# A change to a kernel

A Trainium2 kernel in Tile for eight cores. Each change is traced through the code before it is run; then its result is given, and at the end why.

## The inputs

From the reference program:

~~~python
kernel_name = 'mk_seq_postln_d1_jaxref_r4_a90ee1'
~~~

The reference program's inputs, by name, type and shape, before any split over the cores:

~~~text
L0_attn_x: bfloat16 [1, 4096, 512]
L0_attn_Wq: bfloat16 [2048, 512]
L0_attn_Wk: bfloat16 [512, 512]
L0_attn_Wv: bfloat16 [512, 512]
L0_attn_Wo: bfloat16 [512, 2048]
L0_ffn_SU_ug: bfloat16 [512]
L0_ffn_SU_dp: bfloat16 [2048]
L0_ffn_Wscale_ug: bfloat16 [4096]
L0_ffn_Wscale_dp: bfloat16 [512]
L0_ffn_W_up: bfloat16 [2048, 512]
L0_ffn_W_gate: bfloat16 [2048, 512]
L0_ffn_W_down: bfloat16 [512, 2048]
~~~

## The kernel

This version passes the check below.

~~~python
import numpy as np
import ml_dtypes
import concourse.bass as bass
import concourse.tile as tile
from concourse.libnrt import PhysicalAddress, get_dma_mask_from_physical, logical_to_physical_core_id
from concourse import mybir
BF = mybir.dt.bfloat16
F32 = mybir.dt.float32
ALU = mybir.AluOpType
ACT = mybir.ActivationFunctionType
ALL = ("core_a", "core_b", "hbm")
GROUP = [list(range(8))]
def input_shard_spec():
    return {
        "L0_attn_x": (None, ALL, None),
        "L0_attn_Wq": (ALL, None),
        "L0_attn_Wo": (None, ALL),
        "L0_ffn_Wscale_dp": (ALL,),
        "L0_ffn_W_up": (ALL, None),
        "L0_ffn_W_gate": (ALL, None),
        "L0_ffn_W_down": (ALL, None),
    }
def _hadamard(n):
    h = np.array([[1.0]])
    while h.shape[0] < n:
        h = np.block([[h, h], [h, -h]])
    return h
def _tables():
    bf = ml_dtypes.bfloat16
    ident = np.eye(128)
    h128 = _hadamard(128)
    t4 = np.kron(np.eye(32), _hadamard(4))
    t16 = np.kron(np.eye(8), _hadamard(16))
    kk = np.arange(128)
    mask = np.tile((kk[:, None] <= kk[None, :]).astype(np.float64), (1, 4))
    consts = np.concatenate([ident, h128, t4, t16, mask], axis=1).astype(bf)
    inv = 1.0 / 10000.0 ** (np.arange(0, 128, 2, dtype=np.float32) / 128)
    ang = np.arange(4096, dtype=np.float32)[:, None] * inv.astype(np.float32)
    cos = np.concatenate([np.cos(ang), np.cos(ang)], 1).T
    sin = np.concatenate([-np.sin(ang), np.sin(ang)], 1).T
    rope = np.stack([cos, sin], 1).reshape(128, 2, 8, 512).transpose(2, 0, 1, 3)
    rope = np.ascontiguousarray(rope).astype(bf)
    pre = np.zeros((8, 128, 7, 128))
    for r in range(8):
        for s in range(r):
            pre[r, :, s, :] = np.eye(128)
    return consts, rope, pre.astype(bf)
def kernel(tc, ins, outs):
    nc = tc.nc
    out = outs[0]
    consts_np, rope_np, pre_np = _tables()
    d_const = nc.inline_tensor(consts_np, "k_consts")
    d_rope = nc.inline_tensor(rope_np, "k_rope")
    d_pre = nc.inline_tensor(pre_np, "k_pre")
    pid = nc.sync.partition_id()
    x = ins["L0_attn_x"]
    EPS = 1e-6
    LN_EPS = 1e-5
    ET = mybir.EngineType
    ALL_ENG = {ET.PE, ET.SP, ET.Activation, ET.DVE, ET.Pool}
    def after(inst, *deps, sync=True):
        cls = mybir.DependencyClass.Sync if sync else mybir.DependencyClass.NoSync
        for d in deps:
            tc.add_manual_dep(
                inst.ins, d.ins.name, mybir.DependencyInfo(cls, mybir.DependencyReason.DATA), reason="order"
            )
    from contextlib import ExitStack
    with ExitStack() as st:
        P = st.enter_context(tc.sbuf_pool(name="per", bufs=1))
        W2 = st.enter_context(tc.sbuf_pool(name="tmp", bufs=2))
        A3 = st.enter_context(tc.sbuf_pool(name="att", bufs=3))
        PS = st.enter_context(tc.psum_pool(name="ps", bufs=4))
        PS2 = st.enter_context(tc.psum_pool(name="ps2", bufs=2))
        def ptile(shape, dt, name):
            return P.tile(shape, dt, name=name)
        ident_t = ptile([128, 128], BF, "ident")
        consts = ptile([128, 896], BF, "consts")
        rope = ptile([128, 2, 512], BF, "rope")
        preI = ptile([128, 7, 128], BF, "preI")
        x_nat = ptile([128, 4, 512], BF, "x_nat")
        xT = ptile([128, 4, 512], BF, "xT")
        kfT = ptile([128, 4, 512], BF, "kfT")
        va = ptile([128, 4, 4, 130], BF, "va")
        Sj = ptile([128, 4, 4, 130], BF, "Sj")
        s_tot = ptile([128, 520], BF, "s_tot")
        kf = ptile([128, 4, 4, 128], BF, "kf")
        x1 = kf[:].rearrange("p a b c -> p a (b c)")
        x1T = xT
        neghalf = ptile([128, 1], F32, "neghalf")
        WQ = ptile([128, 8, 1024], BF, "WQ")
        WO = ptile([128, 8, 1024], BF, "WO")
        WUG = ptile([128, 8, 2048], BF, "WUG")
        WD = ptile([128, 8, 1024], BF, "WD")
        S_all = ptile([128, 8, 520], BF, "S_all")
        kvw = ptile([128, 16, 512], BF, "kvw")
        Yv = [WQ[:, :, 0:512], WQ[:, :, 512:1024], kvw[:, 0:8, :], kvw[:, 8:16, :]]
        nat52 = ptile([64, 128], BF, "nat52")
        fsc = ptile([128, 52], F32, "fsc")
        fcg = ptile([128, 16], F32, "fcg")
        fcu = ptile([128, 16], F32, "fcu")
        fsu = ptile([128, 4], F32, "fsu")
        q_cm = st.enter_context(ExitStack())
        N = q_cm.enter_context(tc.sbuf_pool(name="nat", bufs=1))
        QT = q_cm.enter_context(tc.sbuf_pool(name="qtmp", bufs=4))
        wk_nat, wv_nat, wkT, wvT = (kvw[:, 4 * i : 4 * i + 4, :] for i in range(4))
        wq_nat = N.tile([128, 2, 512], BF, name="wq_nat")
        shq = N.tile([128, 1024], BF, name="shq")
        wo_nat = N.tile([128, 4, 256], BF, name="wo_nat")
        wu_nat = N.tile([128, 8, 128], BF, name="wu_nat")
        wg_nat = N.tile([128, 8, 128], BF, name="wg_nat")
        wd_nat = wq_nat[:].rearrange("p a (b c) -> p (a b) c", b=4)
        sho = shq
        shug = N.tile([128, 2048], BF, name="shug")
        shd = wo_nat[:].rearrange("p a b -> p (a b)")
        wdr = N.tile([128, 64], BF, name="wdr")
        cc = st.enter_context(
            tc.collective(
                replica_groups=GROUP,
                shared_outs=[t[:] for t in (WQ, WO, WUG, WD, S_all, kvw)],
                sems=9,
            )
        )
        sems = list(cc.sems)
        def gather(dst, src, sem, dep=()):
            inc = cc.remote_dma_broadcast_einops(dst, src, remote_sem=sem, repeat="R p f -> S p R f")
            for d in dep:
                after(cc.last_trigger, d)
            cc.wait_inc(sem, inc, acquire=[dst])
            return cc.last_trigger
        wsc = ins["L0_ffn_Wscale_ug"]
        def flat_p(ap):
            return ap.rearrange("(c p) -> c p", p=128)
        nc.scalar.dma_start(out=ident_t[:], in_=d_const[:, 0:128])
        xv = x[0].rearrange("(j p) f -> p j f", p=128)
        for h in range(2):
            nc.sync.dma_start(out=x_nat[:, 2 * h : 2 * h + 2, :], in_=xv[:, 2 * h : 2 * h + 2, :])
        nc.sync.dma_start(out=wk_nat, in_=ins["L0_attn_Wk"].rearrange("(j p) f -> p j f", p=128))
        nc.sync.dma_start(out=wq_nat[:], in_=ins["L0_attn_Wq"].rearrange("(j p) f -> p j f", p=128))
        nc.sync.dma_start(out=wv_nat, in_=ins["L0_attn_Wv"].rearrange("(j p) f -> p j f", p=128))
        nc.sync.dma_start(out=rope[:], in_=d_rope[bass.ds(pid, 1)].rearrange("o p t f -> (o p) t f"))
        def load_fold(t, n):
            flat = ins[n].rearrange("a (c p) -> (a c) p", p=128)
            nc.sync.dma_start(out=t, in_=flat.rearrange("(g q) p -> q g p", q=128))
        def load_late(i):
            if i == 1:
                nc.sync.dma_start(out=wo_nat[:], in_=ins["L0_attn_Wo"].rearrange("(j p) f -> p j f", p=128))
                nc.sync.dma_start(out=consts[:], in_=d_const[:, 128:1024])
                load_fold(wd_nat, "L0_ffn_W_down")
            elif i == 2:
                nc.sync.dma_start(out=preI[:], in_=d_pre[bass.ds(pid, 1)].rearrange("o p s e -> (o p) s e"))
                nc.sync.dma_start(
                    out=wdr[:], in_=ins["L0_ffn_Wscale_dp"][:].unsqueeze(0).broadcast_to([128, 64])
                )
            elif i == 3:
                load_fold(wu_nat[:], "L0_ffn_W_up")
            elif i == 4:
                load_fold(wg_nat[:], "L0_ffn_W_gate")
            elif i == 5:
                nc.sync.dma_start(out=nat52[0:32, :], in_=flat_p(wsc[:]))
                nc.sync.dma_start(out=nat52[32:48, :], in_=flat_p(ins["L0_ffn_SU_dp"][:]))
                nc.sync.dma_start(out=nat52[48:52, :], in_=flat_p(ins["L0_ffn_SU_ug"][:]))
        ident = ident_t[:]
        h128 = consts[:, 0:128]
        t4 = consts[:, 128:256]
        t16 = consts[:, 256:384]
        mask = consts[:, 384:896]
        cos = rope[:, 0, :]
        sin = rope[:, 1, :]
        nc.gpsimd.memset(va[:, :, :, 128:130], 1.0)
        nc.gpsimd.memset(neghalf[:], -0.5)
        def mm():
            return PS.tile([128, 512], F32, name="mm")
        def transpose_to(dst, blocks, eng):
            pt = PS.tile([128, 1024], BF, name="mm")
            for i, b in enumerate(blocks):
                nc.tensor.transpose(pt[:, i * 128 : (i + 1) * 128], b, ident)
            src = pt[:, : 128 * len(blocks)]
            if len(dst.shape) == 3:
                src = src.rearrange("p (a b) -> p a b", a=dst.shape[1])
            return nc.vector.tensor_copy(dst, src) if eng == "v" else nc.scalar.copy(dst, src)
        st.enter_context(tc.manual_schedule(engines=ALL_ENG))
        def to_t(src, dst):
            for half in range(2):
                js = (2 * half, 2 * half + 1)
                transpose_to(
                    dst[:, :, half * 256 : (half + 1) * 256],
                    [src[:, j, k * 128 : (k + 1) * 128] for k in range(4) for j in js],
                    "sv"[half],
                )
        to_t(x_nat, xT)
        to_t(wk_nat, wkT)
        for half in range(2):
            transpose_to(
                shq[:].rearrange("p (k r) -> p k r", k=4)[:, 2 * half : 2 * half + 2, :],
                [wq_nat[:, j, k * 128 : (k + 1) * 128] for k in (2 * half, 2 * half + 1) for j in range(2)],
                "sv"[half],
            )
        wq_inc = cc.remote_dma_broadcast_einops(
            WQ[:, :, 0:768], shq[:, 0:768], remote_sem=sems[0], repeat="R p f -> S p R f"
        )
        qf = ptile([128, 16, 512], BF, "qf")
        cb = cos.unsqueeze(1).broadcast_to([128, 2, 512])
        sb = sin.unsqueeze(1).broadcast_to([128, 2, 512])
        late_i = [0]
        feat = []
        def send_wq_rest(dep):
            inc = cc.remote_dma_broadcast_einops(
                WQ[:, :, 768:1024], shq[:, 768:1024], remote_sem=sems[0], repeat="R p f -> S p R f"
            )
            after(cc.last_trigger, dep)
            cc.wait_inc(sems[0], wq_inc + inc, acquire=[WQ[:]])
        def stage_a(hook=None):
            g = len(feat)
            raw = QT.tile([128, 2, 512], BF, name="raw")
            for i in range(2):
                ps = mm()
                for k in range(4):
                    if g < 2:
                        w = wkT[:, k, (2 * g + i) * 128 : (2 * g + i + 1) * 128]
                    else:
                        w = WQ[:, g - 2, :].rearrange("p (k r) -> p k r", k=4)[:, k, i * 128 : (i + 1) * 128]
                    nc.tensor.matmul(ps[:], w, xT[:, k, :], start=(k == 0), stop=(k == 3))
                cp = nc.scalar.copy(raw[:, i, :], ps[:])
                if hook is not None:
                    hook(i)
            t1 = QT.tile([128, 2, 512], BF, name="t1")
            rot = QT.tile([128, 2, 512], BF, name="rot")
            nc.sync.dma_start(out=rot[0:64], in_=raw[64:128])
            swap = nc.sync.dma_start(out=rot[64:128], in_=raw[0:64])
            if g == 0:
                send_wq_rest(cp)
            load_late(late_i[0])
            late_i[0] += 1
            if g in POOL_COS:
                nc.gpsimd.tensor_tensor(t1[:], raw[:], cb, ALU.mult)
            feat.append((raw, t1, rot))
            born.append(now[0])
            return swap
        POOL_COS = (1, 2, 4, 6, 8)
        now = [0]
        born = []
        def tick():
            now[0] += 1
            for g, b in enumerate(born):
                age = now[0] - b
                if age == 2:
                    stage_b(g)
                elif age == 3:
                    stage_e(g)
                elif age == 4:
                    stage_c(g)
        def stage_b(g):
            raw, t1, rot = feat[g]
            if g not in POOL_COS:
                nc.vector.tensor_tensor(t1[:], raw[:], cb, ALU.mult)
            nc.vector.tensor_tensor(rot[:], rot[:], sb, ALU.mult)
            nc.vector.tensor_tensor(t1[:], t1[:], rot[:], ALU.add)
        def stage_e(g):
            raw, t1, rot = feat[g]
            nc.scalar.activation(rot[:], t1[:], ACT.Exp)
            nc.gpsimd.tensor_scalar(raw[:], t1[:], 1.0, 1.0, ALU.mult, ALU.add)
        def stage_c(g):
            raw, t1, rot = feat[g]
            dst = kfT[:, 2 * g : 2 * g + 2, :] if g < 2 else qf[:, 2 * g - 4 : 2 * g - 2, :]
            nc.vector.tensor_scalar(rot[:], rot[:], 1.0, None, ALU.min)
            nc.vector.tensor_tensor(dst, rot[:], raw[:], ALU.max)
        def fold_a(w_nat, tm, half):
            p1 = mm()
            for g in range(4):
                nc.tensor.matmul(p1[:, g * 128 : (g + 1) * 128], w_nat[:, half * 4 + g, :], tm, start=True, stop=True)
            m = W2.tile([128, 512], BF, name="foldm")
            nc.scalar.copy(m[:], p1[:])
            return m
        def fold_b(m, evac, half):
            p2 = mm()
            nc.tensor.matmul(p2[:], h128, m[:], start=True, stop=True)
            evac(half, p2)
        def evac_ug(which):
            def f(half, p2):
                o = shug[:].rearrange("p (w c r) -> p w c r", w=2, c=4)[:, which, :, half * 128 : (half + 1) * 128]
                nc.scalar.copy(o, p2[:].rearrange("p (r c) -> p c r", c=4))
            return f
        def evac_d(half, p2):
            o = shd.rearrange("p (c o) -> p c o", c=16)[:, :, half * 32 : (half + 1) * 32]
            wr = wdr[:, half * 32 : (half + 1) * 32].unsqueeze(1).broadcast_to([128, 16, 32])
            nc.vector.tensor_tensor(o, p2[:].rearrange("p (o c) -> p c o", c=16), wr, ALU.mult)
        folds = [(wd_nat, t16, evac_d, h) for h in range(2)]
        folds += [(wu_nat, t4, evac_ug(0), h) for h in range(2)]
        folds += [(wg_nat, t4, evac_ug(1), h) for h in range(2)]
        prev = []
        def fold(n):
            for _ in range(n):
                cur = None
                if folds:
                    w, tm, ev, h = folds.pop(0)
                    cur = (fold_a(w, tm, h), ev, h)
                if prev:
                    fold_b(*prev.pop())
                if cur is not None:
                    prev.append(cur)
        def transp_kf(jj):
            transpose_to(
                kf[:, 2 * jj : 2 * jj + 2, :, :].rearrange("p a b c -> p (a b c)"),
                [kfT[:, kv, j * 128 : (j + 1) * 128] for j in (2 * jj, 2 * jj + 1) for kv in range(4)],
                "sv"[jj],
            )
        stp = PS2.tile([128, 2, 512], F32, name="num")
        def local_state(j):
            for kv in range(4):
                nc.tensor.matmul(
                    stp[:, kv // 2, (kv % 2) * 256 : (kv % 2) * 256 + 130],
                    kf[:, j, kv, :],
                    va[:, j, kv, :],
                    start=(j == 0 and kv % 2 == 0),
                    stop=True,
                    skip_group_check=True,
                )
            sv = stp[:].rearrange("p b (t w) -> p (b t) w", w=256)[:, :, 0:130]
            if j < 3:
                nc.scalar.copy(Sj[:, j + 1], sv)
            else:
                nc.vector.tensor_copy(s_tot[:].rearrange("p (a b) -> p a b", a=4), sv)
        def v_proj(js):
            for j in js:
                ps = mm()
                for k in range(4):
                    nc.tensor.matmul(ps[:], xT[:, k, j * 128 : (j + 1) * 128], wvT[:, k, :], start=(k == 0), stop=(k == 3))
                nc.scalar.copy(va[:, j, :, 0:128], ps[:].rearrange("p (a b) -> p a b", a=4))
        def send_s():
            inc = cc.remote_dma_broadcast_einops(S_all[:], s_tot[:], remote_sem=sems[1], repeat="R p f -> S p R f")
            cc.wait_inc(sems[1], inc, acquire=[S_all[:]])
        wo_inc = []
        def send_wo(n=1):
            q = len(wo_inc) * 256
            wo_inc.append(
                cc.remote_dma_broadcast_einops(
                    WO[:, :, q : q + 256], sho[:, q : q + 256], remote_sem=sems[2], repeat="R p f -> S p R f"
                )
            )
            if len(wo_inc) == 4:
                cc.wait_inc(sems[2], sum(wo_inc), acquire=[WO[:]])
        def ffn_scales():
            pt = PS.tile([128, 1024], BF, name="mm")
            nc.tensor.transpose(pt[:, 0:52], nat52[0:52, :], ident[0:52, 0:52])
            nc.vector.tensor_copy(fsc[:], pt[:, 0:52])
            nc.gpsimd.tensor_scalar(fcg[:], fsc[:, 16:32], 0.5, 1.0, ALU.mult, ALU.mult)
            nc.gpsimd.tensor_tensor(fcu[:], fsc[:, 0:16], fsc[:, 16:32], ALU.mult)
            nc.gpsimd.tensor_tensor(fcu[:], fcu[:], fsc[:, 32:48], ALU.mult)
            nc.gpsimd.tensor_scalar(fcu[:], fcu[:], float(0.5 / np.sqrt(2048.0)), 1.0, ALU.mult, ALU.mult)
            nc.gpsimd.tensor_scalar(fsu[:], fsc[:, 48:52], float(1.0 / np.sqrt(512.0)), 1.0, ALU.mult, ALU.mult)
        def prefix():
            pp = PS2.tile([128, 2, 512], F32, name="num")
            for b in range(2):
                for r in range(7):
                    nc.tensor.matmul(
                        pp[:, b, 0:260],
                        preI[:, r, :],
                        S_all[:, r, b * 260 : (b + 1) * 260],
                        start=(r == 0),
                        stop=(r == 6),
                    )
            nc.scalar.copy(Sj[:, 0].rearrange("p (b a) w -> p b (a w)", b=2), pp[:, :, 0:260])
        def add_prefix():
            for j in range(1, 4):
                nc.gpsimd.tensor_tensor(Sj[:, j], Sj[:, 0], Sj[:, j], ALU.add)
        stage_a()
        to_t(wv_nat, wvT)
        tick()
        stage_a()
        tick()
        v_proj((0, 1))
        tick()
        v_proj((2, 3))
        tick()
        stage_a()
        tick()
        stage_a()
        transpose_to(
            sho[:].rearrange("p (c o) -> p c o", c=2),
            [wo_nat[:, j, c * 128 : (c + 1) * 128] for c in range(2) for j in range(4)],
            "s",
        )
        tick()
        transp_kf(0)
        transp_kf(1)
        stage_a(hook=lambda i: local_state(i))
        tick()
        stage_a(hook=lambda i: local_state(2 + i))
        send_s()
        tick()
        stage_a()
        send_wo()
        tick()
        stage_a()
        send_wo()
        tick()
        def layernorm(ps, res, dst):
            s = W2.tile([128, 512], F32, name="ln_s")
            nc.vector.tensor_tensor(s[:], ps[:], res, ALU.add)
            rs2 = W2.tile([128, 1], F32, name="ln_rs2")
            mv = W2.tile([128, 2], F32, name="ln_mv")
            def stats():
                bs = W2.tile([128, 6], F32, name="ln_bs")
                nc.vector.bn_stats(bs[:], s[:])
                nc.vector.bn_aggr(mv[:], bs[:])
                rs = W2.tile([128, 1], F32, name="ln_rs")
                nc.vector.tensor_scalar(rs[:], mv[:, 1:2], LN_EPS, None, ALU.add)
                nc.gpsimd.tensor_tensor(rs2[:], rs[:], neghalf[:], ALU.pow)
            def finish():
                nc.vector.tensor_scalar(dst, s[:], mv[:, 0:1], rs2[:], ALU.subtract, ALU.mult)
            return [stats, finish]
        st_sc, st_num, st_nT, st_po = {}, {}, {}, {}
        def tsl(j):
            return slice(j * 128, (j + 1) * 128)
        def step_s(u):
            j, kv = divmod(u, 4)
            ps = mm()
            nc.tensor.matmul(ps[:], kfT[:, kv, tsl(j)], qf[:, 4 * kv : 4 * kv + 4, tsl(j)], start=True, stop=True)
            sc = A3.tile([128, 4, 128], BF, name="sc")
            nc.vector.tensor_tensor(sc[:].rearrange("p a b -> p (a b)"), ps[:], mask, ALU.mult)
            st_sc[u] = sc
        def step_n(u):
            j, kv = divmod(u, 4)
            sc = st_sc.pop(u)
            num = PS2.tile([128, 2, 512], F32, name="num")
            for i in range(4):
                o = num[:, i // 2, (i % 2) * 256 : (i % 2) * 256 + 129]
                nc.tensor.matmul(
                    o, qf[:, 4 * kv + i, tsl(j)], Sj[:, j, kv, 0:129], start=True, stop=False, skip_group_check=True
                )
                nc.tensor.matmul(o, sc[:, i, :], va[:, j, kv, 0:129], start=False, stop=True, skip_group_check=True)
            nv = num[:].rearrange("p b (t w) -> p (b t) w", w=256)
            rd = A3.tile([128, 4, 1], F32, name="rd")
            nc.vector.tensor_scalar(rd[:], nv[:, :, 128:129], EPS, None, ALU.add)
            rd2 = A3.tile([128, 4, 1], F32, name="rd2")
            nc.vector.reciprocal(rd2[:], rd[:])
            nm = A3.tile([128, 4, 128], BF, name="nm")
            if kv % 2:
                nc.vector.tensor_tensor(nm[:], nv[:, :, 0:128], rd2[:].broadcast_to([128, 4, 128]), ALU.mult)
            else:
                for i in range(4):
                    nc.scalar.activation(nm[:, i, :], nv[:, i, 0:128], ACT.Copy, scale=rd2[:, i, :])
            st_num[u] = nm
        def step_t(u):
            nm = st_num.pop(u)
            nT = A3.tile([128, 4, 128], BF, name="nT")
            transpose_to(nT[:].rearrange("p a b -> p (a b)"), [nm[:, i, :] for i in range(4)], "s")
            st_nT[u] = nT
        def step_w(u):
            j, kv = divmod(u, 4)
            nT = st_nT.pop(u)
            if kv == 0:
                st_po[j] = mm()
            po = st_po[j]
            for i in range(4):
                h = 4 * kv + i
                nc.tensor.matmul(
                    po[:],
                    nT[:, i, :],
                    WO[:, h // 2, (h % 2) * 512 : (h % 2 + 1) * 512],
                    start=(h == 0),
                    stop=(h == 15),
                )
            if kv == 3:
                return layernorm(po, x_nat[:, j, :], x1[:, j, :])
            return []
        def step_x(j):
            pt = PS.tile([128, 8, 128], BF, name="mm")
            for k in range(4):
                nc.tensor.transpose(pt[:, k, 0:128], x1[:, j, k * 128 : (k + 1) * 128], ident)
            nc.vector.tensor_tensor(
                x1T[:, :, tsl(j)], pt[:, 0:4, :], fsu[:].unsqueeze(2).broadcast_to([128, 4, 128]), ALU.mult
            )
        hT = qf
        def gate_up(half, R):
            hs = slice(half * 256, (half + 1) * 256)
            wr = WUG[:, R, :].rearrange("p (w c r) -> p w c r", w=2, c=4)
            if R % 2:
                gu = [mm()[:].rearrange("p (b t) -> p b t", b=2) for _ in range(2)]
            else:
                gp = PS2.tile([128, 2, 2, 256], F32, name="num")
                gu = [gp[:, 0], gp[:, 1]]
            for which in (1, 0):
                for b in range(2):
                    for k in range(4):
                        nc.tensor.matmul(
                            gu[1 - which][:, b, :],
                            wr[:, which, k, b * 128 : (b + 1) * 128],
                            x1T[:, k, hs],
                            start=(k == 0),
                            stop=(k == 3),
                            skip_group_check=True,
                        )
            th = QT.tile([128, 2, 256], F32, name="t1")
            for b in range(2):
                nc.scalar.activation(
                    th[:, b, :], gu[0][:, b, :], ACT.Tanh, scale=fcg[:, 2 * R + b : 2 * R + b + 1]
                )
            sg = QT.tile([128, 1024], BF, name="raw")[:, 0:512].rearrange("p (a b) -> p a b", a=2)
            nc.vector.scalar_tensor_tensor(sg, th[:], 1.0, gu[0], ALU.add, ALU.mult)
            for b in range(2):
                nc.vector.scalar_tensor_tensor(
                    hT[:, 2 * R + b, hs],
                    gu[1][:, b, :],
                    fcu[:, 2 * R + b : 2 * R + b + 1],
                    sg[:, b, :],
                    ALU.mult,
                    ALU.mult,
                )
        def route(arm, rank):
            phys = logical_to_physical_core_id(arm.logical - arm.logical % 8 + rank, arm.node_id_4)
            return PhysicalAddress.from_phys(phys, node_id=arm.node_id_4), phys
        def send_to_rank0(dst, src, sem):
            for arm in tc.SwitchCoreId([ET.Pool]):
                me = arm.logical % 8
                pa, phys = route(arm, 0)
                cc.remote_dma(
                    dst[:, me, :],
                    src,
                    remote_sem=sem,
                    pid=pa.pnc,
                    routing_id=pa.rid,
                    dma_engine_mask=get_dma_mask_from_physical(int(arm) % 128, phys),
                )
                if me == 0:
                    total = 0
                    for r in range(8):
                        _, other = route(arm, r)
                        total += get_dma_mask_from_physical(other, phys).bit_count()
                    cc.wait_inc(sem, total, acquire=[dst])
        def down(j):
            pd = mm()
            for c in range(16):
                nc.tensor.matmul(
                    pd[:], hT[:, c, tsl(j)], WD[:, :, c * 64 : (c + 1) * 64], start=(c == 0), stop=(c == 15)
                )
            y = QT.tile([128, 1024], BF, name="rot")[:, 0:512]
            stats, ln = layernorm(pd, x1[:, j, :], y)
            def fin():
                ln()
                if j < 2:
                    inc = cc.remote_dma_broadcast_einops(Yv[j], y, remote_sem=sems[5 + j], repeat="R p f -> S p R f")
                    cc.wait_inc(sems[5 + j], inc, acquire=[Yv[j]])
                else:
                    send_to_rank0(Yv[j], y, sems[5 + j])
                ov = out[0].rearrange("(r j p) f -> j r p f", r=8, j=4)[j]
                nc.sync.dma_start(out=ov.rearrange("r p f -> p r f"), in_=Yv[j])
            return stats, fin
        todo = []
        nfold = [0]
        done = set()
        def do(what):
            if what in done:
                return
            done.add(what)
            k, u = what
            if not 0 <= u < 16:
                return
            if k == "S":
                step_s(u)
            elif k == "N":
                step_n(u)
            elif k == "T":
                step_t(u)
            elif k == "W":
                todo.extend(step_w(u))
        def do_fold():
            fold(1)
            nfold[0] += 1
            if nfold[0] == 3:
                gather(WD[:], shd, sems[4])
            elif nfold[0] == 7:
                gather(WUG[:], shug[:], sems[3])
        prefix()
        stage_a()
        send_wo()
        do(("S", 0))
        tick()
        stage_a()
        send_wo()
        do(("N", 0))
        do(("S", 1))
        tick()
        do(("T", 0))
        do(("N", 1))
        do_fold()
        tick()
        do(("W", 0))
        do(("S", 2))
        do_fold()
        do(("T", 1))
        tick()
        add_prefix()
        do(("N", 2))
        do(("W", 1))
        do_fold()
        tick()
        do(("S", 3))
        do_fold()
        do(("T", 2))
        ffn_scales()
        for u in range(4, 16 + 5):
            do(("S", u))
            do(("N", u - 2))
            if todo:
                todo.pop(0)()
            do(("T", u - 4))
            do(("W", u - 5))
            if nfold[0] < 7:
                do_fold()
            if u >= 11 and (u - 11) % 4 == 0:
                step_x((u - 11) // 4)
            if u == 20:
                todo.pop(0)()
            if u >= 16:
                gate_up(0, u - 16)
        todo.pop(0)()
        gate_up(0, 5)
        gate_up(0, 6)
        step_x(3)
        gate_up(0, 7)
        gate_up(1, 0)
        gate_up(1, 1)
        stats, fin = down(0)
        gate_up(1, 2)
        stats()
        gate_up(1, 3)
        fin()
        stats, fin = down(1)
        gate_up(1, 4)
        stats()
        gate_up(1, 5)
        fin()
        gate_up(1, 6)
        gate_up(1, 7)
        for j in (2, 3):
            stats, fin = down(j)
            stats()
            fin()
~~~

## The check

Each version is built for the chip and then run in the instruction-level simulator with its race detector on. The run must end, and the outputs must be finite and agree with the reference within bounds. A version can fail by a data race, a semaphore race, a deadlock, NaN or inf, wrong values, a read of memory that it has not written, or a refusal by the build. The simulator fills memory that was never written with NaN and refuses most reads of bytes that still belong to an earlier tile. Tile gives a tile its slot at its first write; tiles of one tag take their slots in the order in which the code first writes them, while other ready work may be reordered; a deadlock over slots is found when the kernel is built. The race detector takes semaphore waits and drains, with what follows from them, as order. Queue order serves between TensorE's matmuls and transposes, except in the row-tile case below; on another engine it does not order a compute instruction's write after an earlier compute instruction's read, whatever the distance. It also counts as data races, when nothing orders them, two engines on one PSUM bank and 32-partition quadrant, reads included; two matmuls from different row tiles of one tiling mode into one bank and quadrant; and two Pool instructions in which different Q7 cores both read or both write the same 16 partitions, the cores being counted from each operand's start partition. A wait on an engine's compute instruction covers its earlier compute instructions. Most reads of SBUF or PSUM bytes last written under another tensor's name are refused, padding included.

## Change 1, to the kernel above

~~~diff
--- before.py
+++ after.py
@@ -130,32 +130,33 @@
         wsc = ins["L0_ffn_Wscale_ug"]
         def flat_p(ap):
             return ap.rearrange("(c p) -> c p", p=128)
-        nc.scalar.dma_start(out=ident_t[:], in_=d_const[:, 0:128])
-        xv = x[0].rearrange("(j p) f -> p j f", p=128)
-        for h in range(2):
-            nc.sync.dma_start(out=x_nat[:, 2 * h : 2 * h + 2, :], in_=xv[:, 2 * h : 2 * h + 2, :])
-        nc.sync.dma_start(out=wk_nat, in_=ins["L0_attn_Wk"].rearrange("(j p) f -> p j f", p=128))
-        nc.sync.dma_start(out=wq_nat[:], in_=ins["L0_attn_Wq"].rearrange("(j p) f -> p j f", p=128))
-        nc.sync.dma_start(out=wv_nat, in_=ins["L0_attn_Wv"].rearrange("(j p) f -> p j f", p=128))
+        nc.sync.dma_start(out=ident_t[:], in_=d_const[:, 0:128])
+        nc.scalar.dma_start(out=wq_nat[:], in_=ins["L0_attn_Wq"].rearrange("(j p) f -> p j f", p=128))
+        nc.sync.dma_start(out=x_nat[:], in_=x[0].rearrange("(j p) f -> p j f", p=128))
+        nc.scalar.dma_start(out=wk_nat, in_=ins["L0_attn_Wk"].rearrange("(j p) f -> p j f", p=128))
         nc.sync.dma_start(out=rope[:], in_=d_rope[bass.ds(pid, 1)].rearrange("o p t f -> (o p) t f"))
+        def load_wv():
+            return nc.sync.dma_start(out=wv_nat, in_=ins["L0_attn_Wv"].rearrange("(j p) f -> p j f", p=128))
         def load_fold(t, n):
             flat = ins[n].rearrange("a (c p) -> (a c) p", p=128)
             nc.sync.dma_start(out=t, in_=flat.rearrange("(g q) p -> q g p", q=128))
         def load_late(i):
             if i == 1:
+                load_wv()
+            elif i == 2:
                 nc.sync.dma_start(out=wo_nat[:], in_=ins["L0_attn_Wo"].rearrange("(j p) f -> p j f", p=128))
                 nc.sync.dma_start(out=consts[:], in_=d_const[:, 128:1024])
-                load_fold(wd_nat, "L0_ffn_W_down")
-            elif i == 2:
+            elif i == 3:
                 nc.sync.dma_start(out=preI[:], in_=d_pre[bass.ds(pid, 1)].rearrange("o p s e -> (o p) s e"))
                 nc.sync.dma_start(
                     out=wdr[:], in_=ins["L0_ffn_Wscale_dp"][:].unsqueeze(0).broadcast_to([128, 64])
                 )
-            elif i == 3:
+            elif i == 4:
+                load_fold(wd_nat, "L0_ffn_W_down")
+            elif i == 5:
                 load_fold(wu_nat[:], "L0_ffn_W_up")
-            elif i == 4:
+            elif i == 6:
                 load_fold(wg_nat[:], "L0_ffn_W_gate")
-            elif i == 5:
                 nc.sync.dma_start(out=nat52[0:32, :], in_=flat_p(wsc[:]))
                 nc.sync.dma_start(out=nat52[32:48, :], in_=flat_p(ins["L0_ffn_SU_dp"][:]))
                 nc.sync.dma_start(out=nat52[48:52, :], in_=flat_p(ins["L0_ffn_SU_ug"][:]))
@@ -175,40 +176,34 @@
             for i, b in enumerate(blocks):
                 nc.tensor.transpose(pt[:, i * 128 : (i + 1) * 128], b, ident)
             src = pt[:, : 128 * len(blocks)]
-            if len(dst.shape) == 3:
-                src = src.rearrange("p (a b) -> p a b", a=dst.shape[1])
             return nc.vector.tensor_copy(dst, src) if eng == "v" else nc.scalar.copy(dst, src)
         st.enter_context(tc.manual_schedule(engines=ALL_ENG))
-        def to_t(src, dst):
-            for half in range(2):
-                js = (2 * half, 2 * half + 1)
-                transpose_to(
-                    dst[:, :, half * 256 : (half + 1) * 256],
-                    [src[:, j, k * 128 : (k + 1) * 128] for k in range(4) for j in js],
-                    "sv"[half],
-                )
-        to_t(x_nat, xT)
-        to_t(wk_nat, wkT)
         for half in range(2):
             transpose_to(
                 shq[:].rearrange("p (k r) -> p k r", k=4)[:, 2 * half : 2 * half + 2, :],
                 [wq_nat[:, j, k * 128 : (k + 1) * 128] for k in (2 * half, 2 * half + 1) for j in range(2)],
                 "sv"[half],
             )
-        wq_inc = cc.remote_dma_broadcast_einops(
-            WQ[:, :, 0:768], shq[:, 0:768], remote_sem=sems[0], repeat="R p f -> S p R f"
-        )
+        gather(WQ[:], shq[:], sems[0])
+        def to_t(src, dst):
+            r = []
+            for half in range(2):
+                ks = (2 * half, 2 * half + 1)
+                r.append(
+                    transpose_to(
+                        dst[:, 2 * half : 2 * half + 2, :],
+                        [src[:, j, k * 128 : (k + 1) * 128] for k in ks for j in range(4)],
+                        "sv"[half],
+                    )
+                )
+            return r
+        to_t(x_nat, xT)
+        to_t(wk_nat, wkT)
         qf = ptile([128, 16, 512], BF, "qf")
         cb = cos.unsqueeze(1).broadcast_to([128, 2, 512])
         sb = sin.unsqueeze(1).broadcast_to([128, 2, 512])
         late_i = [0]
         feat = []
-        def send_wq_rest(dep):
-            inc = cc.remote_dma_broadcast_einops(
-                WQ[:, :, 768:1024], shq[:, 768:1024], remote_sem=sems[0], repeat="R p f -> S p R f"
-            )
-            after(cc.last_trigger, dep)
-            cc.wait_inc(sems[0], wq_inc + inc, acquire=[WQ[:]])
         def stage_a(hook=None):
             g = len(feat)
             raw = QT.tile([128, 2, 512], BF, name="raw")
@@ -220,22 +215,19 @@
                     else:
                         w = WQ[:, g - 2, :].rearrange("p (k r) -> p k r", k=4)[:, k, i * 128 : (i + 1) * 128]
                     nc.tensor.matmul(ps[:], w, xT[:, k, :], start=(k == 0), stop=(k == 3))
-                cp = nc.scalar.copy(raw[:, i, :], ps[:])
+                nc.scalar.copy(raw[:, i, :], ps[:])
                 if hook is not None:
                     hook(i)
             t1 = QT.tile([128, 2, 512], BF, name="t1")
             rot = QT.tile([128, 2, 512], BF, name="rot")
             nc.sync.dma_start(out=rot[0:64], in_=raw[64:128])
-            swap = nc.sync.dma_start(out=rot[64:128], in_=raw[0:64])
-            if g == 0:
-                send_wq_rest(cp)
+            nc.sync.dma_start(out=rot[64:128], in_=raw[0:64])
             load_late(late_i[0])
             late_i[0] += 1
             if g in POOL_COS:
                 nc.gpsimd.tensor_tensor(t1[:], raw[:], cb, ALU.mult)
             feat.append((raw, t1, rot))
             born.append(now[0])
-            return swap
         POOL_COS = (1, 2, 4, 6, 8)
         now = [0]
         born = []
@@ -331,13 +323,13 @@
             cc.wait_inc(sems[1], inc, acquire=[S_all[:]])
         wo_inc = []
         def send_wo(n=1):
-            q = len(wo_inc) * 256
+            q = slice(len(wo_inc) * 256, (len(wo_inc) + n) * 256)
             wo_inc.append(
                 cc.remote_dma_broadcast_einops(
-                    WO[:, :, q : q + 256], sho[:, q : q + 256], remote_sem=sems[2], repeat="R p f -> S p R f"
+                    WO[:, :, q], sho[:, q], remote_sem=sems[2], repeat="R p f -> S p R f"
                 )
             )
-            if len(wo_inc) == 4:
+            if n == 2:
                 cc.wait_inc(sems[2], sum(wo_inc), acquire=[WO[:]])
         def ffn_scales():
             pt = PS.tile([128, 1024], BF, name="mm")
@@ -364,32 +356,29 @@
             for j in range(1, 4):
                 nc.gpsimd.tensor_tensor(Sj[:, j], Sj[:, 0], Sj[:, j], ALU.add)
         stage_a()
+        tick()
+        stage_a()
+        tick()
+        stage_a()
+        tick()
         to_t(wv_nat, wvT)
-        tick()
         stage_a()
         tick()
         v_proj((0, 1))
+        stage_a()
         tick()
         v_proj((2, 3))
-        tick()
-        stage_a()
-        tick()
-        stage_a()
+        transp_kf(0)
+        transp_kf(1)
+        stage_a(hook=lambda i: local_state(i))
+        tick()
         transpose_to(
             sho[:].rearrange("p (c o) -> p c o", c=2),
             [wo_nat[:, j, c * 128 : (c + 1) * 128] for c in range(2) for j in range(4)],
             "s",
         )
-        tick()
-        transp_kf(0)
-        transp_kf(1)
-        stage_a(hook=lambda i: local_state(i))
-        tick()
         stage_a(hook=lambda i: local_state(2 + i))
         send_s()
-        tick()
-        stage_a()
-        send_wo()
         tick()
         stage_a()
         send_wo()
@@ -571,16 +560,16 @@
                 gather(WD[:], shd, sems[4])
             elif nfold[0] == 7:
                 gather(WUG[:], shug[:], sems[3])
+        stage_a()
+        send_wo()
+        tick()
         prefix()
         stage_a()
-        send_wo()
+        send_wo(2)
         do(("S", 0))
         tick()
-        stage_a()
-        send_wo()
         do(("N", 0))
         do(("S", 1))
-        tick()
         do(("T", 0))
         do(("N", 1))
         do_fold()
~~~

### Trace

1. The hunks, in order.
 - Loads: `ident_t` moves to SP, `wq_nat` and `wk_nat` to the ACT queue, `x_nat` becomes one DMA, and `wv_nat` becomes `load_wv` at `load_late(1)`. The other late loads shift by up to two places, to index 6.
 - `transpose_to` loses the rearrange of `src` for a three-dimensional `dst`.
 - The `wq` transposes move ahead of `to_t`. `gather(WQ[:], shq[:], sems[0])` replaces two sends and one wait. `to_t` writes whole `k` rows instead of column halves.
 - `stage_a` drops `send_wq_rest` and its return value.
 - `send_wo` takes `n`, with a slice of 256·n columns and the wait at `n == 2`.
 - The main sequence is reordered, with fewer ticks.

2. Loads. The fills use `ident`, `wq_nat`, `x_nat` and `wk_nat`, all issued before the transposes. `load_late(1)` runs in the second `stage_a`, and `to_t(wv_nat, wvT)` is written after the third. `load_late(2)` brings `wo_nat` and `consts`; the `sho` transposes come after the sixth `stage_a`. `load_late(3)` brings `preI` and `wdr`, before `prefix` and `evac_d`. `load_late(4)` loads `wd_nat`, an alias of `wq_nat`, whose transposes were written at the start. Indices 5 and 6 load `wu_nat`, `wg_nat` and `nat52`, ahead of `do_fold` and `ffn_scales`. Every read has a writer earlier in the program, under the same tile, so Tile orders the pair.

3. How many `stage_a` calls remain? Three after the fills, one after `to_t(wv_nat, wvT)`, one after `v_proj((0, 1))`, two with hooks, one before the first `send_wo`, one before the second, one after `prefix`: ten. g runs 0 to 9, so `WQ[:, g - 2, :]` covers 0 to 7 and `qf` covers 16 heads. `load_late` reaches index 6 and needs no more.

4. Is anything used before its `stage_c`? Exactly one tick follows each `stage_a`, so g is born at now = g and `stage_c(g)` runs at tick g+4.
 - `transp_kf` stands after tick 5, where `stage_c(1)` ran; `kfT` is whole. Both `v_proj` calls precede `local_state(0)`, so `va` is too.
 - S0 needs g 2 and 3 (ticks 6, 7) and is written after tick 9.
 - S1 needs g 4 and 5 (8, 9) and follows tick 10.
 - S2 needs g 6 and 7 (10, 11); it is after tick 11, just behind W0.
 - S3 needs g 8 and 9 (12, 13) and follows tick 13, the last one before the loop. The removed tick is therefore matched by the shorter stage sequence.

5. Slots of `QT`, bufs 4. `raw` and `rot` of g+4 are first written at now = g+4, just after `stage_c(g)`, their last reader, in program order. For g = 4, `stage_c(0)` ran at tick 4. For g = 9, `stage_c(5)` ran at tick 9. First writes of `t1`: g1 (Pool, in `stage_a`), g0 (tick 2), g2, g4, then g3 (tick 5). The last reader of `t1` is `stage_e`: g0 at tick 3, g1 at tick 4, so a slot is free for the fifth. No slot cycle arises.

6. Semaphores. `sems[0]` now has one increment and one wait for its own `inc`, with the trigger ahead of the wait. Could cores block one another? Of data, each core's trigger needs only its local `shq` copies, which need `wq_nat` and `ident`; nothing before it waits on a peer's data. `sems[2]`: calls with n = 1, 1, 2. The columns are 0:256, then 256:512 since the list has length 1, then `len` is 2, giving 512:1024. `sum(wo_inc)` counts all three, and the wait comes once, at n = 2. W0 is written afterwards.

7. `sho` is `shq`. The ACT copy that overwrites it is written after the gather that reads `shq`, a write after read on a tracked tile. The WQ data must have left first, and no new cycle follows since `stage_a` number 2 already needs WQ. Y0 and Y1 land in WQ late: a peer sends them only after WUG from every core, and each core's WUG send follows fold matmuls behind its last `stage_a` matmul on TensorE, where MATMULs complete in program order per the Trainium skill's TensorE page.

8. Layout of the new `to_t`. For half 0, blocks are k = 0, 1 with j = 0..3; block (k, j) sits at column (k−2·half)·512 + j·128. `dst[:, 0:2, :]` flattened is the same order. For half 1, k = 2, 3 into `dst[:, 2:4, :]`. Values match the old layout. A PSUM tile of 1024 bf16 is 2 KiB, one bank, so the limit holds.

9. Now the dropped rearrange: `nc.scalar.copy(dst, src)` gets `dst` of [128, 2, 512] and `src` of [128, 1024] (for `shq`, [128, 2, 256] against [128, 512]). Would the builder refuse the differing ranks? The element counts agree: 1024 and 1024, 512 and 512. Each `dst` is dense: the step of its middle dimension is 512 (or 256), equal to the inner count, so it is a single run of step 1. The Trainium skill does not say whether a copy must match shapes. The printed elementwise operations elsewhere keep equal shapes; only matmuls, such as `ps[:]` against `qf[:, 4 * kv : 4 * kv + 4, tsl(j)]`, differ in rank. The check itself is not printed, so no refusal follows from a visible line. It remains the main risk. The hardware walks steps and counts, and both walks name the same elements in order.

10. PSUM rotation of `num`: `stp`, then `pp`, then N0, N1. `stp` is released by the copy in `local_state(3)`, written before `prefix`. N0 reuses its slot, and N1 takes that of `pp` once the copy into `Sj[:, 0]` is done. `Sj[:, 1..3]` are written by the hooks before `add_prefix`, and `N` for j = 1 starts in the later loop. `sc` with three slots holds at most two or three at once, as N0 and N1 free theirs before S2 and S3. Nothing is left open.

11. Weighing. Order, slots, counts and layouts close. The riskiest new access is the copy into a three-dimensional `dst` from a flat `src`; the dense slice `dst[:, 2 * half : 2 * half + 2, :]` makes the two walks equal, though builder strictness about rank is unseen. The riskiest wait, that of `WO`, is closed by `sum(wo_inc)`. The forecast is a pass, with a build refusal as the leading alternative.

Verdict before the run: it passes the check (chance of passing: 77 in 100).

### Result

The version passed the check.

## Why change 1 passed

A near version failed with a data race:

~~~text
concourse.bass_interp.WorkerRaceCondition: Worker process crashed during simulation: 1 (exit code 1), 2 (exit code 1), 3 (exit code 1), 4 (exit code 1), 5 (exit code 1), 6 (exit code 1), 7 (exit code 1), 8 (exit code 1)
Worker 1 raised bass_rust.RaceCondition: Multi-core race on WO_124: prior op issued by core 0, current op issued by core 0 (detected on core 0)
READ(WO_124) without proper synchronization with prior op WRITE(WO_124) that updates collective_2_88 to 2, but this READ only waited on collective_2_88 >= 0.
[cut]
~~~

From that version to this one:

~~~diff
--- before.py
+++ after.py
@@ -324,11 +324,11 @@
         wo_inc = []
         def send_wo(n=1):
-            q = len(wo_inc) * 256
+            q = slice(len(wo_inc) * 256, (len(wo_inc) + n) * 256)
             wo_inc.append(
                 cc.remote_dma_broadcast_einops(
-                    WO[:, :, q : q + 256], sho[:, q : q + 256], remote_sem=sems[2], repeat="R p f -> S p R f"
+                    WO[:, :, q], sho[:, q], remote_sem=sems[2], repeat="R p f -> S p R f"
                 )
             )
-            if len(wo_inc) == 4:
+            if n == 2:
                 cc.wait_inc(sems[2], sum(wo_inc), acquire=[WO[:]])
         def ffn_scales():
@@ -561,14 +561,14 @@
             elif nfold[0] == 7:
                 gather(WUG[:], shug[:], sems[3])
+        stage_a()
+        send_wo()
+        tick()
         prefix()
         stage_a()
-        send_wo()
+        send_wo(2)
         do(("S", 0))
         tick()
-        stage_a()
-        send_wo()
         do(("N", 0))
         do(("S", 1))
-        tick()
         do(("T", 0))
         do(("N", 1))
~~~

The change cuts the WO sends from four calls to three, and the place most easily broken is the line that announces their count. In the passing kernel `if len(wo_inc) == 4:` was met by the fourth `send_wo()`. Here the calls are `send_wo()`, `send_wo()`, `send_wo(2)`, covering columns 0:256, 256:512 and 512:1024. `if n == 2:` fires on the last one and runs `cc.wait_inc(sems[2], sum(wo_inc), acquire=[WO[:]])` before `do(("W", 0))` is written.

The near version had three calls but kept the old body. `len(wo_inc)` ended at 3, so the wait was never declared, and columns 768:1024 were never sent. Its message fits: a read of `WO_124` "only waited on collective_2_88 >= 0" against a write that "updates collective_2_88 to 2". The reader is likely a matmul of `step_w`, since the message names no instruction.

The rule, a settled fact about the collective and matched by the message: `cc.wait_inc`, as called here, holds no engine. It is what makes this core's later accesses to the `acquire=` buffers wait, so without the call no WO read waits for the pushes.

On a chip. No chip run of this version is shown, and a pass in the simulator leaves that open.

The trace in hindsight. The forecast was right. Step 6 decided it: n = 1, 1, 2, the full columns, all three increments summed, one wait, W0 afterwards.

One false phrase, in step 1: the late loads shift "by up to two places". `L0_ffn_W_down` moves from `load_late(1)` to `load_late(4)`, three places; step 2 has it at 4.

Step 9 left open whether the builder accepts a flat `src` with a three-dimensional `dst`; that check is not printed. The result settles it: the copies build and their values agree. Step 11 still ranked that copy as the riskiest access, whereas the near version's run points to the WO wait, which it named second.

To carry over. When a change alters how many times a sending helper is called, recount the calls against the condition that declares `cc.wait_inc`, and check that the slices still cover the whole buffer before its first read.
